# A change to a kernel

A Trainium2 kernel in raw Bass. Each change is traced through the code before it is run; then its result is given, and at the end why.

## The inputs

The reference program's inputs, by name, type and shape:

~~~text
L0_attn_x: float32 [4, 512, 128]
L0_attn_W: float32 [32, 128]
L0_attn_b: float32 [32]
L0_ffn_U1: float32 [128, 32]
L0_ffn_V1: float32 [32, 512]
L0_ffn_b1: float32 [512]
L0_ffn_U2: float32 [512, 32]
L0_ffn_V2: float32 [32, 128]
L0_ffn_b2: float32 [128]
L0_c: float32 [4, 128]
L0_wmod: float32 [128, 768]
L1_attn_Wa: float32 [128, 128]
L1_attn_ba: float32 [128]
L1_attn_Wb: float32 [128, 128]
L1_attn_bb: float32 [128]
L1_attn_Wc: float32 [128, 128]
L1_attn_bc: float32 [128]
L1_ffn_r1_w: float32 [64, 134]
L1_ffn_r1_b: float32 [64]
L1_ffn_r2_w: float32 [32, 64]
L1_ffn_w_up: float32 [32, 512, 128]
L1_ffn_w_down: float32 [32, 128, 256]
L1_ffn_a_up: float32 [16, 256, 128]
L1_ffn_a_down: float32 [16, 128, 128]
L1_c: float32 [4, 128]
L1_wmod: float32 [128, 768]
L2_attn_Wq: float32 [128, 1024]
L2_attn_Wk: float32 [128, 1024]
L2_attn_Wv: float32 [128, 1024]
L2_attn_Wo: float32 [1024, 128]
L2_attn_bo: float32 [128]
L2_ffn_W_r: float32 [128, 128]
L2_ffn_W_k: float32 [128, 128]
L2_ffn_W_v: float32 [128, 128]
L2_ffn_mu_r: float32 [128]
L2_ffn_mu_k: float32 [128]
L2_c: float32 [4, 128]
L2_wmod: float32 [128, 768]
L3_attn_wq: float32 [1024, 128]
L3_attn_wk: float32 [256, 128]
L3_attn_wv: float32 [256, 128]
L3_attn_wo: float32 [128, 1024]
L3_attn_q_norm_w: float32 [64]
L3_attn_k_norm_w: float32 [64]
L3_ffn_wqkv: float32 [2, 128, 1536]
L3_ffn_q_scale: float32 [2, 64]
L3_ffn_k_scale: float32 [2, 64]
L3_ffn_wo: float32 [2, 512, 128]
L3_ffn_ln_g: float32 [2, 128]
L3_ffn_ln_b: float32 [2, 128]
L3_ffn_w1: float32 [2, 128, 682]
L3_ffn_b1: float32 [2, 682]
L3_ffn_w2: float32 [2, 341, 128]
L3_ffn_b2: float32 [2, 128]
L3_c: float32 [4, 128]
L3_wmod: float32 [128, 768]
~~~

## The kernel

This version passes the check below. Parts that the changes do not touch are left out, as marked.

~~~python
from contextlib import ExitStack
import numpy as np
import concourse.bass as bass
from concourse import mybir
F32 = mybir.dt.float32
U32 = mybir.dt.uint32
ALU = mybir.AluOpType
ACT = mybir.ActivationFunctionType
AX_X = mybir.AxisListType.X
C = 128
B = 4
T = 512
N = B * T
PAD = 64
TP = PAD + T
# ... lines 16 to 22 left out
E = 32
CAP = int(1.25 * N / E)
# ... lines 25 to 27 left out
NBLK = T // 64
SHORT = 96
PAIRS = 8
UNROLL = 8
SWAP = [i ^ 1 for i in range(32)]
HID = int(C * 4 * 2 / 3)
# ... lines 34 to 41 left out
def adaln_blocks(nc, d, out):
    ctx = ExitStack()
    with ctx:
# ... lines 45 to 48 left out
        def tmp_sb(name, shape, dt=F32):
            return scope[0].enter_context(nc.sbuf_tensor(name, shape, dt))
# ... lines 51 to 54 left out
        def sem(name):
            if name not in sems:
                sems[name] = ctx.enter_context(nc.semaphore(name))
            return sems[name]
        pair = ctx.enter_context(nc.psum_tensor("pair", [128, 2, 512], F32))
        bank = [pair[:, i, :] for i in range(2)]
# ... lines 61 to 114 left out
        def hb(b):
            return h[:, b, PAD:TP]
# ... lines 117 to 157 left out
        def ln_pe(pe, k, before=None, behind_two=None, behind=None):
# ... lines 159 to 210 left out
        def ln_scaled(pool, k, b):
# ... lines 212 to 216 left out
            scale, bias = (scale1(k, b), shift(k, b)) if k < 8 else (v("ln_g", k - 8), v("ln_b", k - 8))
            nc.gpsimd.tensor_scalar(dst, ln_norm[:, n % 2, :], scale, bias, ALU.mult, ALU.add) \
# ... lines 219 to 232 left out
        def mod_dve(dve, bank_at, lo, hi):
            raw = bank_at[:, 24 * lo:24 * hi].rearrange("p (l i j b) -> p l i j b", i=2, j=3, b=B)
            into = mod[:, lo:hi, :, :].rearrange("p l (i j) b -> p l i j b", j=3)
            above, below = gate_above[:, lo:hi, :, :], gate_below[:, lo:hi, :, :]
            for l in range(hi - lo):
                nc.vector.tensor_copy(into[:, l, :, 0, :], raw[:, l, :, 0, :])
                last = nc.vector.tensor_scalar(into[:, l, :, 1, :], raw[:, l, :, 1, :], 1.0, None, ALU.add)
            last.then_inc(sem("mod_ready"), 1)
            for l in range(hi - lo):
# ... lines 242 to 245 left out
            for l in range(hi - lo):
# ... lines 247 to 250 left out
            for l in range(hi - lo):
                last = nc.vector.tensor_tensor(into[:, l, :, 2, :], above[:, l, :, :], below[:, l, :, :], ALU.add)
# ... lines 253 to 265 left out
        def htok_pe(pe, into, tokens):
            for i in range(TB):
                last = pe.transpose(into[:, 128 * i:128 * i + 128], tokens(i), ident[:, :])
            last.then_inc(sem("htok_raw"), 1)
        def conv_pe(pe):
# ... lines 271 to 287 left out
            for b in range(B):
# ... lines 289 to 294 left out
                last.then_inc(sem("pv_raw"), 1)
# ... lines 296 to 309 left out
        def conv_dve(dve):
# ... lines 311 to 321 left out
            for g in range(4):
                rows = slice(4 * g, 4 * g + 4)
# ... lines 324 to 336 left out
            for b in range(B):
                dve.wait_ge(sem("pv_raw"), b + 1)
# ... lines 339 to 347 left out
        def lr_pe(pe):
            def rank(b):
                pe.wait_ge(sem("h_ready"), 4 + b + 1)
                pe.matmul(bank[RANK_BANK[b]][:, :], lr_u1[:, :], hb(b), start=True, stop=True) \
                  .then_inc(sem("lr_p_raw"), 1)
            def up(b):
# ... lines 354 to 356 left out
                for f in range(FB):
                    lo = 32 * f
                    pe.matmul(bank[4 + f][:, :], lr_v1[lo:lo + 32, :], lr_p[lo:lo + 32, b, :],
# ... lines 360 to 429 left out
        def scan_pe(pe):
            pe.wait_ge(sem("ln_normed"), 12)
            for b in range(B):
# ... lines 433 to 435 left out
                for i in range(3):
                    pe.matmul(scan_banks(b)[i][:, :], scan_w[:, i, :], hb(b), start=True, stop=True) \
# ... lines 438 to 507 left out
        row = tmp_sb("row", [CAP, E])
# ... lines 509 to 534 left out
        def moe_pe(pe):
            pe.wait_ge(sem("moe_loaded"), 112)
            pe.wait_ge(sem("ln_normed"), 16)
            for b in range(B):
                pe.matmul(bank[b][0:64, :], r1_c[:, :], hb(b), start=True, stop=False)
# ... lines 540 to 634 left out
        def moe_tokens_act(act, b):
            htok_act(act, b, B, bank[4 + b])
            nc.scalar.activation(near_zero[:, b, :], hb(b), ACT.Abs).then_inc(sem("moe_magnitude"), 1)
# ... lines 638 to 665 left out
        def moe_stats_dve(dve, b):
            tiles = slice(TB * b, TB * b + TB)
# ... lines 668 to 678 left out
        def moe_dve(dve):
# ... lines 680 to 785 left out
            L(nc.vector.tensor_copy(row[:, :], bank[0][0:CAP, 0:E]))
            L(nc.vector.tensor_tensor(row[:, :], row[:, :], bank[0][0:CAP, E:2 * E], ALU.add))
            nc.vector.tensor_copy(row_from[:, :], row[:, :]).then_inc(sem("moe_rows"), 1)
            L(nc.vector.tensor_scalar(row_none[:, :], row[:, :], 0.0, 4.0 * N, ALU.is_equal, ALU.mult))
            L(nc.vector.tensor_tensor(row[:, :], row[:, :], row_none[:, :], ALU.add))
            nc.vector.tensor_copy(row_to[:, :], row[:, :]).then_inc(sem("moe_rows"), 1)
# ... lines 792 to 885 left out
        UNITS = B * PAIRS
# ... lines 887 to 890 left out
        FILLS = [[(0, 0, t) for t in range(4)], [(1, 0, t) for t in range(4)],
                 [(0, 1, 1), (0, 1, 2), (0, 1, 3), (0, 3, 3)], [(1, 1, 1), (1, 1, 2), (1, 1, 3), (1, 3, 3)],
                 [(0, 2, 2), (0, 2, 3), (1, 2, 2), (1, 2, 3)]]
        CHUNK_AT = {c: 128 * (4 * f + i) for f, fill in enumerate(FILLS) for i, c in enumerate(fill)}
# ... lines 895 to 899 left out
        softT = tmp_sb("softT", [128, len(FILLS) * 512])
        neg_max = tmp_sb("neg_max", [128, 2, 8])
# ... lines 902 to 905 left out
        def keys(t):
# ... lines 907 to 913 left out
        def att_project(pe, u, piece):
            b, p = divmod(u, PAIRS)
            if piece == 0 and p == 0:
                pe.wait_ge(sem("h_ready"), 16 + b + 1)
            if u or piece:
                pe.wait_ge(sem("proj_read"), 3 * u + piece)
            if piece < 2:
                last = pe.matmul(bank[0][:, :], att_w[:, p, piece, :], hb(b), start=True, stop=True)
# ... lines 922 to 926 left out
        def att_scores(pe, u, s):
# ... lines 928 to 931 left out
            if 3 * u + s >= 2:
                before, step = divmod(3 * u + s - 2, 3)
                pe.wait_ge(sem("s_exp"), 8 * before + STEP_END[step])
            for t, at in STEPS[s]:
                for hd in range(2):
                    lo = 64 * hd
                    last = pe.matmul(score_bank(u, s, hd)[:, at:at + keys(t)],
                                     q_rope[u % 2][lo:lo + 64, 128 * t:128 * t + 128],
                                     k_rope[u % 2][lo:lo + 64, 0:keys(t)], start=True, stop=True)
# ... lines 941 to 952 left out
        def att_values(pe, u, chunks):
            if chunks[0] == 0:
                if u:
                    pe.wait_ge(sem("pair_added"), added(u - 1))
                pe.wait_ge(sem("proj_read"), 3 * u + 3)
            for jc in chunks:
                pe.wait_ge(sem("pt_ready"), 5 * u + (2, 4, 5, 4)[jc])
                for hd in range(2):
                    lo, at = 64 * hd, CHUNK_AT[hd, jc, jc]
                    last = pe.matmul(bank[7][lo:lo + 64, 128 * jc:T], v_tok[u % 3][:, jc, lo:lo + 64],
                                     softT[:, at:at + T - 128 * jc], start=(jc == 0), stop=(jc == 2))
            if jc == 2:
                last.then_inc(sem("pv_raw"), 1)
# ... lines 966 to 985 left out
        def att_pe(pe):
            for u in range(-2, UNITS + 1):
                score, project, work, out = 0 <= u + 1 < UNITS, u + 2 < UNITS, 0 <= u < UNITS, u >= 1
                if score:
                    att_scores(pe, u + 1, 0)
                if project and u > -2:
# ... lines 992 to 1008 left out
                if project and u > -2:
# ... lines 1010 to 1016 left out
                if project:
# ... lines 1018 to 1026 left out
        def att_exps(act, u, s, hd):
            par = u % 2
            act.wait_ge(sem("s_max"), 8 * u + STEP_END[s] - (0 if hd else len(STEPS[s])))
            for t, at in STEPS[s]:
                n = stat_at(t, hd)
                nc.scalar.activation(soft[par][:, hd, TILE_AT[t]:TILE_AT[t] + keys(t)],
                                     score_bank(u, s, hd)[:, at:at + keys(t)], ACT.Exp, scale=-1.0,
                                     bias=neg_max[:, par, n:n + 1], accum_out=exp_sum[:, par, n:n + 1]) \
# ... lines 1035 to 1040 left out
        def att_act(act):
            def transposed(u, f):
                if f == 0 and u:
                    act.wait_ge(sem("pv_raw"), B + u)
                act.wait_ge(sem("pt_raw"), 5 * u + f + 1)
                nc.scalar.activation(softT[:, 512 * f:512 * f + 512], bank[5 + (5 * u + f) % 2][:, :], ACT.Copy) \
                  .then_inc(sem("pt_ready"), 1)
            def values(u):
                act.wait_ge(sem("proj_raw"), 3 * u + 3)
                if u >= 3:
                    act.wait_ge(sem("pv_raw"), B + u - 2)
                nc.scalar.activation(v_tok[u % 3][:, :, :], bank[0][:, :].rearrange("p (i c) -> p i c", i=TB),
                                     ACT.Copy).then_inc(sem("proj_read"), 1)
            def norm(u, hd, t):
                act.wait_ge(sem("s_inv"), 2 * u + 1)
                n = stat_at(t, hd)
                p = soft[u % 2][:, hd, TILE_AT[t]:TILE_AT[t] + keys(t)]
                return nc.scalar.activation(p, p, ACT.Copy, scale=exp_inv[:, u % 2, n:n + 1])
            for u in range(-2, UNITS + 1):
                score, project, work = 0 <= u + 1 < UNITS, u + 2 < UNITS, 0 <= u < UNITS
# ... lines 1061 to 1081 left out
                if project:
# ... lines 1083 to 1092 left out
        def att_rope(dve, u, piece):
            dve.wait_ge(sem("proj_raw"), 3 * u + piece + 1)
            if u:
                dve.wait_ge(sem("roped"), 4 * u - 2 + 2 * piece)
            nc.vector.tensor_tensor(rope_part[2 * piece][:, :], bank[0][:, :], rope_tab[:, 2 * piece, :], ALU.mult)
            nc.vector.stream_shuffle(rope_part[2 * piece + 1][:, :], bank[0][:, :], SWAP) \
              .then_inc(sem("proj_read"), 1)
        def att_maxes(dve, u, s, hd):
            dve.wait_ge(sem("s_raw"), 3 * u + s + 1)
            for t, at in STEPS[s]:
                n = stat_at(t, hd)
                sc = score_bank(u, s, hd)[:, at:at + keys(t)]
                nc.vector.tensor_tensor_reduce(sc, sc, att_mask[:, T - keys(t):T], -1.0, 3e38, ALU.add, ALU.min,
                                               neg_max[:, u % 2, n:n + 1]).then_inc(sem("s_max"), 1)
# ... lines 1107 to 1119 left out
        def att_dve(dve):
# ... lines 1121 to 1127 left out
            def norm(u, hd, t):
                dve.wait_ge(sem("s_inv"), 2 * u + (1 if t >= 2 else 2))
                n = stat_at(t, hd)
                p = soft[u % 2][:, hd, TILE_AT[t]:TILE_AT[t] + keys(t)]
                return nc.vector.tensor_scalar(p, p, exp_inv[:, u % 2, n:n + 1], None, ALU.mult)
            def heads(u):
                dve.wait_ge(sem("pv_raw"), B + u + 1)
# ... lines 1135 to 1137 left out
            def add(u):
                b = u // PAIRS
                if u % PAIRS == 0:
                    dve.wait_ge(sem("h_ready"), 16 + b + 1)
                    nc.vector.tensor_scalar(x[:, b, :], x[:, b, :], gate_bo[:, b:b + 1], None, ALU.add) \
                      .then_inc(sem("pair_added"), 1)
                dve.wait_ge(sem("att_out"), u + 1)
                dve.wait_ge(sem("pair_added"), added(u) - 1)
                nc.vector.scalar_tensor_tensor(x[:, b, :], bank[7][:, :], gate(4, b), x[:, b, :], ALU.mult, ALU.add) \
                  .then_inc(sem("pair_added"), 1)
            link(dve, "dve", nc.vector.tensor_scalar(gate_bo[:, :], mod[:, 2, 2, :], v("attn2_bo"), None, ALU.mult))
            for u in range(-2, UNITS + 1):
                score, project, out = 0 <= u + 1 < UNITS, u + 2 < UNITS, u >= 1
# ... lines 1151 to 1157 left out
                if project and u > -2:
# ... lines 1159 to 1164 left out
                if project and u > -2:
# ... lines 1166 to 1179 left out
        def att_pool(pool):
            def rope(u, piece):
                into = (q_rope, k_rope)[piece][u % 2]
                pool.wait_ge(sem("proj_read"), 3 * u + piece + 1)
                nc.gpsimd.tensor_tensor(rope_part[2 * piece + 1][:, :], rope_part[2 * piece + 1][:, :],
                                        rope_tab[:, 2 * piece + 1, :], ALU.mult).then_inc(sem("roped"), 1)
                if u >= 2:
                    pool.wait_ge(sem("s_raw"), 3 * u - 3)
                pool.wait_ge(sem("roped"), 4 * u + 2 * piece + 1)
                nc.gpsimd.tensor_tensor(into[:, :], rope_part[2 * piece][:, :], rope_part[2 * piece + 1][:, :],
# ... lines 1190 to 1200 left out
        shifted = tmp_sb("shifted", [C, B, TP])
# ... lines 1202 to 1204 left out
        under.append(scope[0])
        scope[0] = ExitStack()
        mix_move, mix_r = scaled_tab[:, 0:2, :], scaled_tab[:, 2:4, :]
        mix_k, mix_gate = shifted[:, 0:2, PAD:TP], shifted[:, 2:4, PAD:TP]
# ... lines 1209 to 1222 left out
        def mix_gates(act, b):
# ... lines 1224 to 1231 left out
            nc.scalar.activation(e, e, ACT.Exp, scale=-1.0).then_inc(sem("mix_gated"), 1)
# ... lines 1233 to 1235 left out
            nc.scalar.activation(below, below, ACT.Exp, scale=-1.0).then_inc(sem("mix_gated"), 1)
# ... lines 1237 to 1256 left out
              .then_inc(sem("x_ready"), 1)
        def mix_moves(pool, b):
            pool.wait_ge(sem("h_ready"), 20 + b + 1)
            if b >= 2:
                pool.wait_ge(sem("mix_in"), 2 * b - 2)
# ... lines 1262 to 1279 stand in the diff
                    "soft": [tmp_sb(f"win_soft{i}_{tag}", [128, NBLK, keys]) for i in range(2)],
                    "softT": tmp_sb(f"win_softT_{tag}", [128, NBLK * 128]),
                    "neg_max": tmp_sb(f"win_neg_max_{tag}", [128, 2, NBLK]),
                    "sum": tmp_sb(f"win_sum_{tag}", [128, 2, NBLK]),
                    "inv": tmp_sb(f"win_inv_{tag}", [128, 2, NBLK]),
                    "out": [tmp_sb(f"win_out{i}_{tag}", [128, T]) for i in range(2)],
                    "sq": tmp_sb(f"win_sq_{tag}", [128, 2, T]),
# ... lines 1287 to 1293 stand in the diff
        def side(hd, half):
            return hd ^ half
        def win_scores(pe, W, a, u, key_parts, mask=None):
            if u:
                pe.wait_ge(sem("win_exp"), W.at("win_exp", u))
            if mask is not None:
                for half in range(2):
                    for hd in range(2):
                        lo, to = 64 * hd, 64 * side(hd, half)
                        pe.matmul(bank[2 + half][to:to + 64, :], ident_bf[lo:lo + 64, lo:lo + 64],
                                  mask[lo:lo + 64, 512 * half:512 * half + 512], start=True, stop=True)
            for k in range(4):
                for n in range(len(key_parts(k))):
                    for half in range(2):
                        j = 4 * half + k
                        at, keys = key_parts(j)[n]
                        for hd in range(2):
                            lo, to = 64 * hd, 64 * side(hd, half)
                            src = keys(lo)
                            last = pe.matmul(bank[2 + half][to:to + 64, 128 * k + at:128 * k + at + src.shape[-1]],
                                             a["q"][u % 2][lo:lo + 64, 64 * j:64 * j + 64], src,
                                             start=mask is None, stop=True, skip_group_check=mask is not None)
# ... lines 1316 to 1341 stand in the diff
                j = 4 * half + k
                nc.scalar.activation(a["soft"][u % 2][:, j, :], bank[2 + half][:, 128 * k:128 * k + a["keys"]], ACT.Exp,
                                     bias=a["neg_max"][:, u % 2, j:j + 1],
                                     scale=1.0 if rq is None else rq[:, u % 2, j:j + 1]).then_inc(sem("win_exp"), 1)
        def win_transposed(act, W, a, u, half):
# ... lines 1347 to 1353 stand in the diff
        def win_sums(dve, W, a, u, half):
            js = slice(4 * half, 4 * half + 4)
            dve.wait_ge(sem("win_exp"), W.at("win_exp", u, 4 * half + 4))
            nc.vector.tensor_reduce(a["sum"][:, u % 2, js], a["soft"][u % 2][:, js, :], AX_X, ALU.add) \
              .then_inc(sem("win_summed"), 1)
        def win_inverse(dve, W, a, u, half):
            js = slice(4 * half, 4 * half + 4)
            dve.wait_ge(sem("win_summed"), W.at("win_summed", u, half + 1))
            nc.vector.reciprocal(a["inv"][:, u % 2, js], a["sum"][:, u % 2, js]).then_inc(sem("win_inv"), 1)
        def win_heads(dve, W, a, u):
# ... lines 1364 to 1370 stand in the diff
            add(u // W.pairs).then_inc(sem("pair_added"), 1)
        def win_divide(pool, W, a, u, half):
            js = slice(4 * half, 4 * half + 4)
            pool.wait_ge(sem("win_inv"), W.at("win_inv", u, half + 1))
            nc.gpsimd.tensor_tensor(a["soft"][u % 2][:, js, :], a["soft"][u % 2][:, js, :],
                                    a["inv"][:, u % 2, js].unsqueeze(2).to_broadcast([128, 4, a["keys"]]), ALU.mult) \
              .then_inc(sem("win_normed"), 1)
        next_block()
        kv_k = [tmp_sb(f"kv_k{i}", [128, B, TP]) for i in range(2)]
# ... lines 1380 to 1385 left out
        start = dict({m: 0 for m in PLAIN}, pv_raw=B + B * PAIRS, pair_added=B + B * PAIRS)
        W6 = Window(PAIRS * B, PAIRS, start, PLAIN)
# ... lines 1388 to 1391 left out
        def kv_key(pe, j):
# ... lines 1393 to 1397 left out
            pe.matmul(bank[(2, 6)[j % 2]][:, :], kv_w[:, 0, 128 * (j % 2):128 * (j % 2) + 128], hb(b),
# ... lines 1399 to 1419 left out
        def kv_root(act, j):
            act.wait_ge(sem("kv_ssq"), j + 1)
            nc.scalar.activation(kv_log[:, j % 2, :], bank[3][:, :], ACT.Ln, bias=rms_eps[:, 0:1],
                                 scale=1.0 / 64).then_inc(sem("kv_logged"), 1)
# ... lines 1424 to 1426 left out
            nc.scalar.activation(kv_rs[:, j % 2, :], kv_log[:, j % 2, :], ACT.Exp, scale=-0.5) \
# ... lines 1428 to 1433 left out
        def kv_scale(dve, j):
            dve.wait_ge(sem("kv_rs_ready"), j + 1)
            nc.vector.scalar_tensor_tensor(kv_k[j % 2][:, j // 2, PAD:TP], bank[(2, 6)[j % 2]][:, :], v("kn_w"),
# ... lines 1437 to 1491 left out
        def mid_dve(dve):
            link(dve, "dve", nc.vector.tensor_scalar(q_w8[:, :], v("qn_w"), 0.125, None, ALU.mult))
            for i in range(2):
                link(dve, "dve", nc.vector.memset(kv_k[i][:, :, 0:PAD], 0.0))
# ... lines 1496 to 1522 left out
        def alibi_pe(pe):
            pe.wait_ge(sem("ln_normed"), 28)
            pe.wait_ge(sem("x_ready"), 20)
            W, a = W6, A6
            def key_parts(u):
                b, p = divmod(u, PAIRS)
                return lambda j: [(0, lambda lo: kv_k[p % 2][lo:lo + 64, b, 64 * j + 128 - SHORT:64 * j + 128])]
            def project(u):
                if u >= 2:
                    pe.wait_ge(sem("win_q"), W.at("win_q", u, -1))
                pe.matmul(bank[5 * (u % 2)][:, :], alibi_wq[:, u % PAIRS, :], hb(u // PAIRS), start=True, stop=True) \
                  .then_inc(sem("win_proj"), 1)
            def square_sums(u):
                pe.wait_ge(sem("win_sq"), W.at("win_sq", u, 1))
                if u:
                    pe.wait_ge(sem("win_log"), W.at("win_log", u))
                else:
                    pe.wait_ge(sem("kv_v_read"), 4 * B)
                pe.matmul(bank[1][:, :], head_sum[:, :], a["sq"][:, u % 2, :], start=True, stop=True) \
                  .then_inc(sem("win_ssq"), 1)
            def scores(u):
                if u == 0:
                    pe.wait_ge(sem("kv_key"), 2 * B)
                pe.wait_ge(sem("win_q"), W.at("win_q", u, 1))
                win_scores(pe, W, a, u, key_parts(u))
            def transpose(u, half):
                win_transpose(pe, W, a, u, half)
# ... lines 1550 to 1553 left out
            for s in slots(W):
                left = W.units - s
# ... lines 1556 to 1558 left out
                if left == 2:
                    pe.wait_ge(sem("win_log"), W.after()["win_log"])
                    ln_variance(pe, 7, 0)
                on(W, output, s - 1)
                if left == 2:
                    pe.wait_ge(sem("win_q"), W.after()["win_q"])
                    ln_centred(pe, 7, 1)
                if left == 1:
                    ln_variance(pe, 7, 1)
                on(W, project, s + 3)
                on(W, values, s)
                if left == 3:
                    pe.wait_ge(sem("win_q"), W.at("win_q", W.units - 1))
                    ln_centred(pe, 7, 0)
                if left == 1:
# ... lines 1574 to 1578 left out
        def alibi_act(act):
            W, a = W6, A6
            def square(u):
                act.wait_ge(sem("win_proj"), W.at("win_proj", u, 1))
                if u >= 2:
                    act.wait_ge(sem("win_ssq"), W.at("win_ssq", u, -1))
                nc.scalar.activation(a["sq"][:, u % 2, :], bank[5 * (u % 2)][:, :], ACT.Square) \
                  .then_inc(sem("win_sq"), 1)
            def log(u):
                act.wait_ge(sem("win_ssq"), W.at("win_ssq", u, 1))
                nc.scalar.activation(a["log"][:, 0, :], bank[1][:, :], ACT.Ln, bias=rms_eps[:, 0:1],
                                     scale=1.0 / 64).then_inc(sem("win_log"), 1)
            def root(u):
                act.wait_ge(sem("win_log"), W.at("win_log", u, 1))
                if u:
                    act.wait_ge(sem("win_q"), W.at("win_q", u))
                nc.scalar.activation(a["rs"][:, 0, :], a["log"][:, 0, :], ACT.Exp, scale=-0.5) \
                  .then_inc(sem("win_rs"), 1)
# ... lines 1597 to 1600 left out
            for s in slots(W):
                left = W.units - s
# ... lines 1603 to 1606 left out
                if left == 2:
                    ln_squared(act, 7, 0)
                on(W, exps, s + 1, 0)
                on(W, square, s + 3)
                on(W, exps, s + 1, 1)
                if left == 2:
                    ln_root(act, 7, 0)
                    ln_squared(act, 7, 1)
                if left == 1:
# ... lines 1616 to 1620 left out
        def alibi_dve(dve):
            W, a = W6, A6
# ... lines 1623 to 1625 left out
            def bias(u, half):
                p, tiles, js = u % PAIRS, win_tiles(a, half), slice(4 * half, 4 * half + 4)
                dve.wait_ge(sem("win_s"), W.at("win_s", u, 1))
                nc.vector.scalar_tensor_tensor(tiles, alibi_rel[:, js, :], v(("slope", "slope_other")[half], p), tiles,
                                               ALU.mult, ALU.add).then_inc(sem("win_biased"), 1)
            def maxes(u, half):
                dve.wait_ge(sem("win_biased"), W.at("win_biased", u, half + 1))
                nc.vector.tensor_reduce(a["neg_max"][:, u % 2, 4 * half:4 * half + 4], win_tiles(a, half), AX_X, ALU.max,
                                        negate=True).then_inc(sem("win_max"), 1)
            def query(u):
                dve.wait_ge(sem("win_rs"), W.at("win_rs", u, 1))
                if u >= 2:
                    dve.wait_ge(sem("win_s"), W.at("win_s", u, -1))
                nc.vector.scalar_tensor_tensor(a["q"][u % 2][:, :], bank[5 * (u % 2)][:, :], q_w8[:, 0:1],
                                               a["rs"][:, 0, :], ALU.mult, ALU.mult).then_inc(sem("win_q"), 1)
            def heads(u):
                win_heads(dve, W, a, u)
            def add(u):
                win_add(dve, W, u, lambda b: nc.vector.scalar_tensor_tensor(
# ... lines 1645 to 1649 left out
            for s in slots(W):
                left = W.units - s
                on(W, heads, s - 1)
                if left < 2:
                    ln_normed(dve, 7, 1 - left)
                on(W, bias, s + 1, 0)
                on(W, maxes, s + 1, 0)
                on(W, bias, s + 1, 1)
                on(W, add, s - 1)
                on(W, maxes, s + 1, 1)
# ... lines 1660 to 1670 left out
        def alibi_pool(pool):
            for u in range(W6.units):
                win_divide(pool, W6, A6, u, 0)
                win_divide(pool, W6, A6, u, 1)
        def alibi_sp(sp):
            sp.wait_ge(sem("h_ready"), 17)
            sp.dma_start(kv_w[:, :, :], d["kv_w"]).then_inc(sem("kv_loaded"), 16)
            sp.dma_start(alibi_wq[:, :, :], d["alibi_wq"]).then_inc(sem("kv_loaded"), 16)
            sp.dma_start(alibi_wo[:, :, :], d["alibi_wo"]).then_inc(sem("kv_loaded"), 16)
            sp.dma_start(alibi_rel[:, :, :], d["alibi_rel"]).then_inc(sem("kv_loaded"), 16)
        next_block()
# ... lines 1682 to 1687 stand in the diff
        log_q = tmp_sb("log_q", [128, 2, NBLK // 2])
        rs_q = tmp_sb("rs_q", [128, NBLK])
        rq = tmp_sb("rq", [128, 2, NBLK])
        raw_max = tmp_sb("raw_max", [128, 2, NBLK])
        w1 = tmp_sb("w1", [C, 2, 2 * HID])
        w2 = tmp_sb("w2", [128, 2, 3, C])
        mlp_gelu = [tmp_sb(f"mlp_gelu{i}", [128, T]) for i in range(2)]
        mlp_hid = win_part[0:3]
        mlp_in = [htok[:, TB * b:TB * b + TB, :].rearrange("p j c -> p (j c)") for b in range(B)]
        qk_tab = rope_tab
# ... lines 1698 to 1704 stand in the diff
              .then_inc(sem("shifted"), 1)
        def scale_tables(dve, l):
            for j, name in enumerate(("q_scale", "q_scale_rot", "k_scale", "k_scale_rot")):
                link(dve, "dve", nc.vector.tensor_scalar(scaled_tab[:, j, :], qk_tab[:, j, :], v(name, l), None, ALU.mult))
        def local_pe(pe, l):
            W, a = layers[l], A7
            def tokens(b, lo, n):
                return shifted[:, b, PAD + lo:PAD + lo + n]
            def key_parts(u):
                k = win_k[u % 2]
                def parts(j):
                    if j % 2:
                        return [(0, lambda lo: k[lo:lo + 64, 64 * j:64 * j + 128])]
                    return [(0, lambda lo: k[lo:lo + 64, PAD + 64 * j:PAD + 64 * j + 64]),
                            (64, lambda lo: k[lo:lo + 64, 64 * j:64 * j + 64])]
                return parts
            def project(u, piece):
                b, p = divmod(u, LP)
                w = att_w[:, LP * l + p, piece, :]
                if piece == 0 and p == 0:
                    pe.wait_ge(sem("shifted"), 8 * l + b + 1)
                if piece == 0 and u:
                    pe.wait_ge(sem("win_log"), W.at("win_log", u, -1))
                elif piece == 0 and l:
# ... lines 1729 to 1740 stand in the diff
                    for t in range(TB):
                        last = pe.matmul(bank[5][:, 128 * t:128 * t + 128], tokens(b, 128 * t, 128), w,
                                         start=True, stop=True)
                last.then_inc(sem("win_proj"), 1)
            def query_sums(u):
                pe.wait_ge(sem("win_sq"), W.at("win_sq", u, 1))
                pe.wait_ge(sem("win_turned"), W.at("win_turned", u, 1))
                if u:
                    pe.wait_ge(sem("win_log"), W.at("win_log", u))
                for k in range(4):
                    for half in range(2):
                        for hd in range(2):
                            lo, to, j = 64 * hd, 64 * side(hd, half), 4 * half + k
                            last = pe.matmul(bank[half][to:to + 64, k:k + 1], a["sq"][lo:lo + 64, 0, 64 * j:64 * j + 64],
                                             head_sum[lo:lo + 64, lo:lo + 1], start=True, stop=True)
                last.then_inc(sem("win_ssq"), 1)
            def key_sums(u):
                pe.wait_ge(sem("win_sq"), W.at("win_sq", u, 2))
                pe.wait_ge(sem("win_log"), W.at("win_log", u, 1))
                pe.matmul(bank[1][:, :], head_sum[:, :], a["sq"][:, 1, :], start=True, stop=True) \
                  .then_inc(sem("win_ssq"), 1)
            def values_of(u, j):
                return v_odd[u % 3][:, j // 2, :] if j % 2 else v_even[u % 3][:, j // 2, :]
            def scores(u):
# ... lines 1765 to 1768 left out
                pe.wait_ge(sem("win_k"), W.at("win_k", u, 1))
                win_scores(pe, W, a, u, key_parts(u), mask_bf)
            def transpose(u, half):
                win_transpose(pe, W, a, u, half)
            def values(u):
                if l and u == 0:
                    pe.wait_ge(sem("mlp_added"), B)
                n = W.units * l + u
# ... lines 1777 to 1792 stand in the diff
                on(W, output, s - 1)
                if left == 2:
                    pe.wait_ge(sem("win_v_read"), W.after()["win_v_read"])
                    ln_centred(pe, k, 1)
# ... lines 1797 to 1803 stand in the diff
                if left == 1:
                    ln_centred(pe, k, 2)
            ln_variance(pe, k, 2)
        def local_act(act, l):
            W, a, k = layers[l], A7, 8 + l
            if l:
                nc.scalar.preload_act_table_set("natural_log_exp_and_others")
            def square(u, j):
                act.wait_ge(sem("win_proj"), W.at("win_proj", u, j + 1))
                if u:
                    act.wait_ge(sem("win_ssq"), W.at("win_ssq", u, j - 1))
                nc.scalar.activation(a["sq"][:, j, :], bank[5 * j][:, :], ACT.Square).then_inc(sem("win_sq"), 1)
            def query_log(u):
                act.wait_ge(sem("win_ssq"), W.at("win_ssq", u, 1))
                if u:
                    act.wait_ge(sem("win_rs"), W.at("win_rs", u))
                nc.scalar.activation(log_q[:, :, :], pair[:, :, 0:NBLK // 2], ACT.Ln, bias=tiny[:, 0:1],
                                     scale=2.0 ** 30).then_inc(sem("win_log"), 1)
            def query_root(u):
                act.wait_ge(sem("win_log"), W.at("win_log", u, 1))
                if u:
                    act.wait_ge(sem("win_rq"), W.at("win_rq", u))
                nc.scalar.activation(rs_q[:, :], log_q[:, :, :].rearrange("p h k -> p (h k)"), ACT.Exp, scale=-0.5,
                                     bias=ln_clip[:, 0:1]).then_inc(sem("win_rs"), 1)
            def key_log(u):
                act.wait_ge(sem("win_ssq"), W.at("win_ssq", u, 2))
                nc.scalar.activation(a["log"][:, 1, :], bank[1][:, :], ACT.Ln, bias=tiny[:, 0:1], scale=2.0 ** 30) \
                  .then_inc(sem("win_log"), 1)
            def key_root(u):
                act.wait_ge(sem("win_log"), W.at("win_log", u, 2))
                if u:
                    act.wait_ge(sem("win_k"), W.at("win_k", u))
                nc.scalar.activation(a["rs"][:, 1, :], a["log"][:, 1, :], ACT.Exp, scale=-0.5, bias=ln_clip[:, 0:1]) \
                  .then_inc(sem("win_rs"), 1)
            def take_values(u):
                act.wait_ge(sem("win_proj"), W.at("win_proj", u, 3))
                if u >= 3:
                    act.wait_ge(sem("pv_raw"), W.at("pv_raw", u, -2))
                tiles = bank[5][:, :].rearrange("p (i c) -> p i c", i=TB)
                nc.scalar.activation(v_odd[u % 3][:, :, :], tiles, ACT.Copy).then_inc(sem("win_v_read"), 1)
            def transposed(u, half):
                win_transposed(act, W, a, u, half)
            def exps(u, half):
# ... lines 1847 to 1865 stand in the diff
                if left == 1:
                    ln_root(act, k, 1)
                    ln_squared(act, k, 2)
            ln_root(act, k, 2)
            ln_squared(act, k, 3)
            ln_root(act, k, 3)
        def local_dve(dve, l):
            W, a, k = layers[l], A7, 8 + l
            def rotate(u, j):
                dve.wait_ge(sem("win_sq"), W.at("win_sq", u, j + 1))
                if u:
                    dve.wait_ge(sem("win_sum"), W.at("win_sum", u, 2 * j - 2))
                nc.vector.tensor_tensor(win_part[2 * j][:, :], bank[5 * j][:, :], scaled_tab[:, 2 * j, :], ALU.mult)
                nc.vector.stream_shuffle(win_part[2 * j + 1][:, :], bank[5 * j][:, :], SWAP).then_inc(sem("win_turned"), 1)
            def maxes(u, half):
# ... lines 1881 to 1927 stand in the diff
        def local_pool(pool, l):
            W, a = layers[l], A7
            def rotate(u, j):
                swapped = win_part[2 * j + 1][:, :]
                pool.wait_ge(sem("win_turned"), W.at("win_turned", u, j + 1))
                nc.gpsimd.tensor_tensor(swapped, swapped, scaled_tab[:, 2 * j + 1, :], ALU.mult) \
                  .then_inc(sem("win_sum"), 1)
# ... lines 1935 to 1941 stand in the diff
                if u >= 2:
                    pool.wait_ge(sem("win_exp"), W.at("win_exp", u - 1))
                nc.gpsimd.tensor_scalar(rq[:, u % 2, :], rs_q[:, :], 1e12, None, ALU.min).then_inc(sem("win_rq"), 1)
# ... lines 1945 to 1955 stand in the diff
                nc.gpsimd.memset(win_k[i][:, 0:PAD], 0.0).then_inc(sem("local_cleared"), 1)
                pool.wait_ge(sem("local_cleared"), i + 1)
            for i in range(3):
                nc.gpsimd.memset(v_even[i][64:128, 0, :], 0.0).then_inc(sem("local_cleared"), 1)
# ... lines 1960 to 1966 left out
        def local_sp(sp):
# ... lines 1968 to 1971 left out
            for l in range(2):
                W = layers[l]
                for u in range(W.units):
                    moved = sem(f"v_moved{(W.units * l + u) % 3}")
                    sp.wait_ge(sem("win_v_read"), W.at("win_v_read", u, 1))
# ... lines 1977 to 1982 left out
        def mlp_pe(pe, l):
            def up(f):
# ... lines 1985 to 1990 left out
                for half in range(2):
                    lo = HID * half + 128 * c
                    last = pe.matmul(up_bank(f, half)[0:n, :], w1[:, l, lo:lo + n], mlp_in[b], start=True, stop=True)
                last.then_inc(sem("up_raw"), 1)
            def down(f):
# ... lines 1996 to 2000 left out
                if c == 0 and b >= 2:
                    pe.wait_ge(sem("mlp_added"), B * l + b - 1)
# ... lines 2003 to 2023 left out
        def mlp_dve(dve, l, then):
            def update(b):
                dve.wait_ge(sem("mlp_hid_read"), 12 * l + 3 * b + 3)
                nc.vector.scalar_tensor_tensor(hb(b), down_bank(b)[:, :], v("b2", l), hb(b), ALU.add, ALU.add) \
                  .then_inc(sem("mlp_added"), 1)
                dve.wait_ge(sem("mlp_added"), B * l + b + 1)
# ... lines 2030 to 2043 left out
        def final_dve(dve, b):
            nc.vector.scalar_tensor_tensor(x[:, b, :], hb(b), gate(7, b), x[:, b, :], ALU.mult, ALU.add) \
# ... lines 2046 to 2085 left out
        def _(pool):
# ... lines 2087 to 2092 left out
            nc.gpsimd.memset(h[:, :, 0:PAD], 0.0)
# ... lines 2094 to 2187 left out
def _layouts(a):
# ... lines 2189 to 2249 left out
    def pairs(w):
# ... lines 2251 to 2304 left out
~~~

## The check

Each version is built for the chip and then run in the instruction-level simulator with its race detector on. The run must end, and the outputs must be finite and agree with the reference within bounds. A version can fail by a data race, a semaphore race, a deadlock, NaN or inf, wrong values, a read of memory that it has not written, or a refusal by the build. The simulator fills memory that was never written with NaN and refuses most reads of bytes that still belong to an earlier tile.

## Change 1, to the kernel above

~~~diff
--- before.py
+++ after.py
@@ -1262,18 +1262,26 @@
             nc.gpsimd.tensor_tensor(mix_move[:, b % 2, :], hb(b), hh(b, -1, T), ALU.subtract) \
               .then_inc(sem("mix_moved"), 1)
         class Window:
-            def __init__(self, units, pairs, start, per):
-                self.units, self.pairs, self.start, self.per = units, pairs, start, per
+            def __init__(self, units, pairs, start, per, summed=False):
+                self.units, self.pairs, self.start, self.per, self.summed = units, pairs, start, per, summed
+            def last(self, u):
+                return u % self.pairs == self.pairs - 1
+            def pv_bank(self):
+                return bank[4 if self.summed else 6]
+            def pt_bank(self, half):
+                return bank[7 if self.summed or half else 4]
             def at(self, name, u, k=0):
                 return self.start[name] + u * self.per[name] + k
+            def rows_at(self, u):
+                return self.start["row_added"] + u // self.pairs
             def after(self):
                 return {m: self.start[m] + self.units * c for m, c in self.per.items()}
         ROTATED = {"win_proj": 3, "win_sq": 2, "win_turned": 2, "win_ssq": 2, "win_log": 2, "win_rs": 2, "win_rq": 1,
                    "win_sum": 4, "win_q": 0, "win_k": 1, "win_v_read": 1, "win_s": 1, "win_biased": 2,
                    "win_max": 2, "win_exp": 8, "win_summed": 2, "win_inv": 2, "win_normed": 2, "win_pt": 2, "win_pt_read": 2,
-                   "pv_raw": 1, "win_pv_read": 1, "win_out": 1, "pair_added": 1}
+                   "pv_raw": 1, "win_pv_read": 1, "win_out": 1, "pair_added": 0}
         PLAIN = dict(ROTATED, win_proj=1, win_sq=1, win_turned=0, win_ssq=1, win_log=1, win_rs=1, win_rq=0, win_sum=0,
-                     win_q=1, win_k=0, win_v_read=0)
+                     win_q=1, win_k=0, win_v_read=0, pair_added=1)
         def win_alloc(tag, keys):
             return {"keys": keys,
                     "q": [tmp_sb(f"win_q{i}_{tag}", [128, T]) for i in range(2)],
@@ -1287,7 +1295,7 @@
                     "log": tmp_sb(f"win_log_{tag}", [128, 2, T]),
                     "rs": tmp_sb(f"win_rs_{tag}", [128, 2, T])}
         def slots(W):
-            return range(-3, W.units + 1)
+            return range(-4, W.units + 1)
         def on(W, step, u, *rest):
             if 0 <= u < W.units:
                 step(u, *rest)
@@ -1316,26 +1324,33 @@
             last.then_inc(sem("win_s"), 1)
         def win_transpose(pe, W, a, u, half):
             pe.wait_ge(sem("win_normed"), W.at("win_normed", u, half + 1))
-            if u:
+            if W.summed and (u or half):
+                pe.wait_ge(sem("win_pt_read"), W.at("win_pt_read", u, half))
+            elif u:
                 pe.wait_ge(sem("win_pt_read"), W.at("win_pt_read", u, half - 1))
             for k in range(4):
-                last = pe.transpose(bank[4 + 3 * half][0:a["keys"], 128 * k:128 * k + 128],
+                last = pe.transpose(W.pt_bank(half)[0:a["keys"], 128 * k:128 * k + 128],
                                     a["soft"][u % 2][:, 4 * half + k, :], ident[:, :])
             last.then_inc(sem("win_pt"), 1)
         def win_values(pe, W, a, u, values_of):
-            if u:
+            if u and W.summed:
+                pe.wait_ge(sem("win_pv_read"), W.at("win_pv_read", u))
+            elif u:
                 pe.wait_ge(sem("pair_added"), W.at("pair_added", u))
             for half in range(2):
                 pe.wait_ge(sem("win_pt_read"), W.at("win_pt_read", u, half + 1))
                 for j in range(4 * half, 4 * half + 4):
                     for hd in range(2):
                         lo, at = 64 * hd, 128 * j + 64 * side(hd, half)
-                        last = pe.matmul(bank[6][lo:lo + 64, 64 * j:64 * j + 64], values_of(u, j)[:, lo:lo + 64],
+                        last = pe.matmul(W.pv_bank()[lo:lo + 64, 64 * j:64 * j + 64], values_of(u, j)[:, lo:lo + 64],
                                          a["softT"][0:a["keys"], at:at + 64], start=True, stop=True)
             last.then_inc(sem("pv_raw"), 1)
         def win_output(pe, W, a, u, wo):
             pe.wait_ge(sem("win_pv_read"), W.at("win_pv_read", u, 1))
-            pe.matmul(bank[6][:, :], wo, a["out"][u % 2][:, :], start=True, stop=True).then_inc(sem("win_out"), 1)
+            if W.summed and u and u % W.pairs == 0:
+                pe.wait_ge(sem("row_added"), W.rows_at(u))
+            pe.matmul(bank[6][:, :], wo, a["out"][u % 2][:, :], start=not W.summed or u % W.pairs == 0,
+                      stop=not W.summed or W.last(u)).then_inc(sem("win_out"), 1)
         def win_exps(act, W, a, u, half, rq=None):
             act.wait_ge(sem("win_max"), W.at("win_max", u, half + 1))
             for k in range(4):
@@ -1347,7 +1362,7 @@
             if u and half == 0:
                 act.wait_ge(sem("pv_raw"), W.at("pv_raw", u))
             act.wait_ge(sem("win_pt"), W.at("win_pt", u, half + 1))
-            nc.scalar.activation(a["softT"][0:a["keys"], 512 * half:512 * half + 512], bank[4 + 3 * half][0:a["keys"], :],
+            nc.scalar.activation(a["softT"][0:a["keys"], 512 * half:512 * half + 512], W.pt_bank(half)[0:a["keys"], :],
                                  ACT.Copy).then_inc(sem("win_pt_read"), 1)
         def win_tiles(a, half):
             return bank[2 + half][:, :].rearrange("p (j k) -> p j k", j=4)[:, :, 0:a["keys"]]
@@ -1364,7 +1379,7 @@
             dve.wait_ge(sem("pv_raw"), W.at("pv_raw", u, 1))
             if u >= 2:
                 dve.wait_ge(sem("win_out"), W.at("win_out", u, -1))
-            nc.vector.tensor_copy(a["out"][u % 2][:, :], bank[6][:, :]).then_inc(sem("win_pv_read"), 1)
+            nc.vector.tensor_copy(a["out"][u % 2][:, :], W.pv_bank()[:, :]).then_inc(sem("win_pv_read"), 1)
         def win_add(dve, W, u, add):
             dve.wait_ge(sem("win_out"), W.at("win_out", u, 1))
             dve.wait_ge(sem("pair_added"), W.at("pair_added", u))
@@ -1682,6 +1697,7 @@
         LP = 4
         A7 = win_alloc("local", 128)
         win_part = [tmp_sb(f"win_part{i}", [128, T]) for i in range(4)]
+        k_turned = tmp_sb("k_turned", [128, T])
         win_k = [tmp_sb(f"win_k{i}", [128, TP]) for i in range(2)]
         v_odd = [tmp_sb(f"v_odd{i}", [128, TB, 128]) for i in range(3)]
         v_even = [tmp_sb(f"v_even{i}", [128, TB, 128]) for i in range(3)]
@@ -1698,7 +1714,8 @@
         mask_in = htok[:, 0:NBLK, :].rearrange("p j k -> p (j k)")
         layers = []
         for l in range(2):
-            layers.append(Window(LP * B, LP, (layers[-1] if l else W6).after(), ROTATED))
+            before = dict((layers[-1] if l else W6).after(), row_added=B * l)
+            layers.append(Window(LP * B, LP, before, ROTATED, summed=True))
         def shift_dve(dve, b):
             nc.vector.tensor_copy(shifted[0:64, b, PAD:TP], h[0:64, b, PAD:TP])
             nc.vector.tensor_copy(shifted[64:128, b, PAD:TP], h[64:128, b, PAD - 1:TP - 1]) \
@@ -1729,12 +1746,14 @@
                     pe.wait_ge(sem("mlp_added"), 3)
                 elif piece == 0:
                     pe.wait_ge(sem("ln_normed"), 31)
-                if piece == 1 and u:
-                    pe.wait_ge(sem("win_v_read"), W.at("win_v_read", u))
+                if piece == 1 and u >= 2:
+                    pe.wait_ge(sem("win_v_read"), W.at("win_v_read", u, -1))
+                elif piece == 1 and u:
+                    pe.wait_ge(sem("win_turned"), W.at("win_turned", u))
                 elif piece == 1:
                     pe.wait_ge(sem("ln_normed"), 32 + 4 * l)
                 if piece == 2:
-                    pe.wait_ge(sem("win_turned"), W.at("win_turned", u, 2))
+                    pe.wait_ge(sem("win_turned"), W.at("win_turned", min(u + 1, W.units - 1), 2))
                 if piece < 2:
                     last = pe.matmul(bank[5 * piece][:, :], w, tokens(b, 0, T), start=True, stop=True)
                 else:
@@ -1777,16 +1796,19 @@
                 pe.wait_ge(sem(f"v_moved{n % 3}"), 32 * (n // 3 + 1))
                 win_values(pe, W, a, u, values_of)
             def output(u):
+                if l and u == 0:
+                    pe.wait_ge(sem("mlp_added"), B)
                 win_output(pe, W, a, u, att_wo[:, LP * l + u % LP, :])
             k = 8 + l
             for s in slots(W):
                 left = W.units - s
                 on(W, scores, s + 1)
+                on(W, query_sums, s + 3)
                 on(W, transpose, s, 0)
-                on(W, project, s + 2, 1)
-                on(W, query_sums, s + 2)
+                on(W, project, s + 3, 1)
                 on(W, transpose, s, 1)
-                on(W, key_sums, s + 2)
+                on(W, project, s + 4, 0)
+                on(W, key_sums, s + 3)
                 if left == 2:
                     pe.wait_ge(sem("win_log"), W.after()["win_log"])
                     ln_variance(pe, k, 0)
@@ -1797,7 +1819,6 @@
                 if left == 1:
                     ln_variance(pe, k, 1)
                 on(W, project, s + 2, 2)
-                on(W, project, s + 3, 0)
                 on(W, values, s)
                 if left == 3:
                     ln_centred(pe, k, 0)
@@ -1847,19 +1868,19 @@
                 win_exps(act, W, a, u, half, rq)
             for s in slots(W):
                 left = W.units - s
+                on(W, query_log, s + 3)
                 on(W, transposed, s, 0)
-                on(W, square, s + 2, 1)
-                on(W, query_log, s + 2)
+                on(W, square, s + 3, 1)
                 on(W, transposed, s, 1)
                 if left == 2:
                     ln_squared(act, k, 0)
                 on(W, exps, s + 1, 0)
+                on(W, square, s + 4, 0)
                 on(W, exps, s + 1, 1)
-                on(W, key_log, s + 2)
-                on(W, key_root, s + 2)
-                on(W, square, s + 3, 0)
+                on(W, key_log, s + 3)
+                on(W, key_root, s + 3)
                 on(W, take_values, s + 2)
-                on(W, query_root, s + 2)
+                on(W, query_root, s + 3)
                 if left == 2:
                     ln_root(act, k, 0)
                     ln_squared(act, k, 1)
@@ -1881,47 +1902,49 @@
                 dve.wait_ge(sem("win_s"), W.at("win_s", u, 1))
                 nc.vector.tensor_reduce(raw_max[:, u % 2, 4 * half:4 * half + 4], win_tiles(a, half), AX_X, ALU.max,
                                         negate=True).then_inc(sem("win_biased"), 1)
-            def scaled_maxes(u, half):
-                js = slice(4 * half, 4 * half + 4)
+            def scaled_maxes(u):
                 dve.wait_ge(sem("win_rq"), W.at("win_rq", u, 1))
-                dve.wait_ge(sem("win_biased"), W.at("win_biased", u, half + 1))
-                nc.vector.tensor_tensor(a["neg_max"][:, u % 2, js], raw_max[:, u % 2, js], rq[:, u % 2, js], ALU.mult) \
-                  .then_inc(sem("win_max"), 1)
+                dve.wait_ge(sem("win_biased"), W.at("win_biased", u, 2))
+                nc.vector.tensor_tensor(a["neg_max"][:, u % 2, :], raw_max[:, u % 2, :], rq[:, u % 2, :], ALU.mult) \
+                  .then_inc(sem("win_max"), 2)
             def key(u):
                 dve.wait_ge(sem("win_sum"), W.at("win_sum", u, 4))
                 dve.wait_ge(sem("win_rs"), W.at("win_rs", u, 1))
                 if u >= 2:
                     dve.wait_ge(sem("win_s"), W.at("win_s", u, -1))
-                nc.vector.scalar_tensor_tensor(win_k[u % 2][:, PAD:TP], a["rs"][:, 1, :], 1e12, win_part[2][:, :],
+                nc.vector.scalar_tensor_tensor(win_k[u % 2][:, PAD:TP], a["rs"][:, 1, :], 1e12, k_turned[:, :],
                                                ALU.min, ALU.mult).then_inc(sem("win_k"), 1)
             def heads(u):
                 win_heads(dve, W, a, u)
             def add(u):
-                win_add(dve, W, u, lambda b: nc.vector.tensor_tensor(hb(b), hb(b), bank[6][:, :], ALU.add))
+                if W.last(u):
+                    dve.wait_ge(sem("win_out"), W.at("win_out", u, 1))
+                    row = hb(u // LP)
+                    nc.vector.tensor_tensor(row, row, bank[6][:, :], ALU.add).then_inc(sem("row_added"), 1)
             def sums(u, half):
                 win_sums(dve, W, a, u, half)
             def inverse(u, half):
                 win_inverse(dve, W, a, u, half)
             for s in slots(W):
                 left = W.units - s
-                on(W, rotate, s + 2, 0)
+                on(W, rotate, s + 3, 0)
                 on(W, maxes, s + 1, 0)
+                on(W, maxes, s + 1, 1)
+                on(W, scaled_maxes, s + 1)
                 on(W, heads, s - 1)
                 if left < 2:
                     ln_normed(dve, k, 1 - left)
-                on(W, maxes, s + 1, 1)
-                on(W, scaled_maxes, s + 1, 0)
-                on(W, scaled_maxes, s + 1, 1)
-                on(W, rotate, s + 2, 1)
+                on(W, rotate, s + 3, 1)
+                on(W, key, s + 2)
                 if 2 <= left < 5:
+                    dve.wait_ge(sem("row_added"), B * l + 4 - left + 1)
                     shift_dve(dve, 4 - left)
+                on(W, add, s - 1)
                 on(W, sums, s + 1, 0)
-                on(W, add, s - 1)
                 on(W, inverse, s + 1, 0)
                 on(W, sums, s + 1, 1)
                 on(W, inverse, s + 1, 1)
-                on(W, key, s + 2)
-            dve.wait_ge(sem("pair_added"), W.after()["pair_added"])
+            dve.wait_ge(sem("row_added"), B * l + B)
             shift_dve(dve, 3)
             ln_normed(dve, k, 2)
             ln_normed(dve, k, 3)
@@ -1935,7 +1958,9 @@
                 pool.wait_ge(sem("win_sum"), W.at("win_sum", u, 2 * j + 1))
                 if j == 0 and u >= 2:
                     pool.wait_ge(sem("win_s"), W.at("win_s", u, -1))
-                into = win_part[2] if j else a["q"][u % 2]
+                if j and u:
+                    pool.wait_ge(sem("win_k"), W.at("win_k", u))
+                into = k_turned if j else a["q"][u % 2]
                 nc.gpsimd.tensor_tensor(into[:, :], win_part[2 * j][:, :], swapped, ALU.add).then_inc(sem("win_sum"), 1)
             def scale(u):
                 pool.wait_ge(sem("win_rs"), W.at("win_rs", u, 2))
@@ -1945,11 +1970,11 @@
             def divide(u, half):
                 win_divide(pool, W, a, u, half)
             for s in slots(W):
-                on(W, rotate, s + 2, 0)
-                on(W, rotate, s + 2, 1)
+                on(W, rotate, s + 3, 0)
+                on(W, rotate, s + 3, 1)
                 on(W, divide, s + 1, 0)
                 on(W, divide, s + 1, 1)
-                on(W, scale, s + 2)
+                on(W, scale, s + 3)
         def clear_pool(pool):
             pool.wait_ge(sem("pair_added"), W6.after()["pair_added"])
             for i in range(2):
~~~

### Trace

**Step 1. Hunks in order.**
- `Window`: new flag `summed`, plus `last`, `pv_bank` (bank 4 or 6), `pt_bank` (bank 7 for summed) and `rows_at`. `pair_added` becomes 0 per unit in `ROTATED` and 1 in `PLAIN`.
- `slots`: starts at -4 instead of -3.
- `win_transpose`, `win_transposed`: both halves use bank 7 for summed windows, with a wait on `win_pt_read`.
- `win_values`, `win_heads`: bank 4 for summed windows, with a wait on `win_pv_read`.
- `win_output`: accumulates over 4 pairs in bank 6, with a wait on `row_added`.
- New buffer `k_turned`, [128, 512] fp32, 2 KiB per partition.
- `layers`: a `row_added` start of 0 or 4, and `summed=True`.
- `project`: new waits for pieces 1 and 2.
- `local_pe` order: query_sums s+3, project(·,1) s+3, project(·,0) s+4, key_sums s+3, project(·,2) still s+2.
- `local_act`: query_log, square(·,1), key_log and the roots at s+3; square(·,0) at s+4.
- `local_dve`: rotate at s+3, one `scaled_maxes` with an increment of 2, `key` reads `k_turned`, `add` runs once per row.
- `local_pool`: rotate and scale at s+3, with a wait on `win_k` before writing `k_turned`.

**Step 2. Window counts.** Layer 0 starts from `W6.after()`, and `before` adds `row_added=0`. Layer 1 takes `layers[0].after()` with `row_added=4`. `after` walks only `per`, which has no `row_added`, so no key is missing. `pair_added` stays constant through the local layers, and `clear_pool` uses `W6.after()`, which still counts 1 per unit through `PLAIN`. These agree.

**Step 3. Slot -4 for the alibi window.** Printed steps reach at most s+3, which is -1 at s = -4, so `on` skips them. `left` is units + 4, which matches none of the tests for 1, 2 or 3. Lines 1556 to 1558 and others in those loops are left out, so nothing is claimed about them.

**Step 4. Accumulation in bank 6.** Does one group survive four pairs? Output(0) has `start` true, outputs 1 to 3 have it false, and output(4) has it true. Before output(4), PE waits for `row_added` >= start + 1, which `add(3)` gives after reading bank 6. The values matmuls, each with `start=True`, now go to bank 4, so they do not clear bank 6's bits; the Trainium skill's PSUM page limits the clear to the output's own bank. Between outputs of a row no printed local step writes bank 6. The banks used by `ln_variance` and `ln_centred` are not printed.

**Step 5. Bank 7 for both halves.** Transpose(0,1) waits for `win_pt_read` >= start + 1, the read of half 0. Transpose(1,0) waits for start + 2. Values(u) waits for both reads. For bank 4, values(u) waits for `win_pv_read` at start + u, the copy made by heads(u-1). Each overwrite follows its read.

**Step 6. `win_max` by 2.** Exps(u,0) waits for 2u+1 and exps(u,1) for 2u+2; the single increment takes the count from 2u to 2u+2. Before it, `win_rq` for unit u follows `win_exp` at(u-1), so all exps of u-2 have read `neg_max[u%2]`. The Trainium skill lists compute semaphores as incrementing by 1; whether a step of 2 is refused is not settled by the printed lines.

**Step 7. Order of `win_proj` increments.** All three pieces increment one semaphore, and `ROTATED` gives it 3 per unit. Waits of the form at(u, j+1) therefore assume the order (u,0), (u,1), (u,2). Does the new PE order keep that? With start taken as 0:
- s = -4: project(0,0), count 1.
- s = -3: query_sums(0), project(0,1) count 2, project(1,0) count 3, key_sums(0). project(-1,2) is skipped.
- s = -2: query_sums(1), project(1,1) count 4, project(2,0) count 5, key_sums(1), project(0,2) count 6.
- s = -1: project(2,1) count 7, project(3,0) count 8, project(1,2) count 9.

The order is now (0,0), (0,1), (1,0), (1,1), (2,0), (0,2). Project(1,0) is the third increment, where it used to be the fourth.

**Step 8. Who waits on those counts.** The untouched line in `square` is `act.wait_ge(sem("win_proj"), W.at("win_proj", u, j + 1))`. Square(0,0) needs 1 and square(0,1) needs 2; both are met properly. Square(1,0) needs 3·1 + 0 + 1 = 4, yet its own projection yields only 3. The fourth increment is project(1,1), in PE slot -2.

Can PE reach project(1,1)? In slot -2, scores(-1) is skipped and `on(W, query_sums, s + 3)` comes first, as query_sums(1). Its first wait is `pe.wait_ge(sem("win_sq"), W.at("win_sq", u, 1))`, that is 2·1 + 1 = 3. The first two squares are (0,0) and (0,1); the third is square(1,0).

**Step 9. Closing the cycle.** On ScalarE, slot -4 issues square(0,0). Slot -3 issues query_log(0), square(0,1), then square(1,0) through `on(W, square, s + 4, 0)`. It waits for `win_proj` >= 4, which only PE's project(1,1) can supply. PE stands earlier in its own queue, at query_sums(1), waiting for `win_sq` >= 3, which only square(1,0) can supply. Each engine's stream waits in order, so neither passes its wait.

Could another increment help? The only printed `win_proj` increment in this layer is the one ending `project`, and project(0,2) comes later still on PE. `win_sq` increments only in `square` during this layer, and its start is what the alibi units leave. If alibi's total had missed its constant, the passing version's waits would not have lined up either; alibi's `project` and `square` give one each per unit, matching `PLAIN`. The cycle stands on every schedule.

**Step 10. Steps before the stall.** Query_sums(0) needs `win_sq` 1 and `win_turned` 1, supplied by square(0,0) and rotate(0,0), whose `win_sq` wait is also 1. Project(1,0) waits for `win_log` at(1,-1) = 1, which is query_log(0), so bank 0 is free. Key_sums(0) needs `win_sq` 2 and `win_log` 1. None overlaps an unread bank. Pool's rotate(0,1) writes `k_turned` before DVE's key(0) reads it, by `win_sum` 4.

**Step 11. Later places.** take_values(0) waits for `win_proj` 3, which project(1,0) would meet before project(0,2), so it would read bank 5 too early. On ScalarE it lies in slot -2, behind the blocked square(1,0), so it is never reached. `k_turned` adds 2 KiB; the total cannot be formed from the printed lines.

**Step 12. Weighing.** Two faults come from the same reordering: the PE and ScalarE cycle, certain and first met at unit 1 of layer 0, and the early take_values, which lies behind it. The increment of 2 and the space growth are minor doubts about the build. The forecast is that the run stops with PE at query_sums(1) and ScalarE at square(1,0).

Verdict before the run: it deadlocks (chance of passing: 3 in 100).

### Result

The version deadlocked.

~~~text
DeadlockException: Deadlock detected!
simulate(): machine quiescent with 9 timeline(s) still parked — deadlock:
  Core 0: ACT waits for PE, PE waits for ACT.
  Core 0: ACT is stuck at I-4049 (EventSemaphore, just before kernel.py:1836): win_proj (Sem212) is 35 and must be >= 36. PE I-14374 (Matmult, kernel.py:1758) would add 1, but comes 17 instructions after I-14356, where PE is stuck; 92 more instructions would add to it.
  Core 0: PE is stuck at I-14356 (EventSemaphore, just before kernel.py:1773): win_sq (Sem213) is 34 and must be >= 35. ACT I-4050 (Activation, kernel.py:1836) would add 1, but comes 1 instruction after I-4049, where ACT is stuck; 61 more instructions would add to it.
  Core 0: SP is stuck at I-159 (DMACopy, kernel.py:2002): win_v_read (Sem135) is 0 and must be >= 1. ACT I-4072 (Activation, kernel.py:1864) would add 1, but comes 14 instructions after I-4049, where ACT is stuck; 31 more instructions would add to it.
  Core 0: DVE is stuck at I-8247 (EventSemaphore, just before kernel.py:1899): win_sq (Sem213) is 34 and must be >= 35. ACT I-4050 (Activation, kernel.py:1836) would add 1, but comes 1 instruction after I-4049, where ACT is stuck; 61 more instructions would add to it.
  Core 0: PL is stuck at I-1054 (TensorScalarPtr, kernel.py:1969): win_rs (Sem165) is 32 and must be >= 34. ACT I-4054 (Activation, kernel.py:1857)
~~~

## Trying a fix

Steps 7 to 9, and 11, found it. With start 32, ACT's `win_proj` 35 >= 36 is square(1,0); PE's `win_sq` 34 >= 35 is query_sums(1). PL's entry is cut. Pieces 0 and 1 need one ordered count, piece 2 another; locally idle `win_q` serves.

~~~diff
--- before.py
+++ after.py
@@ -1277,6 +1277,6 @@
             def after(self):
                 return {m: self.start[m] + self.units * c for m, c in self.per.items()}
-        ROTATED = {"win_proj": 3, "win_sq": 2, "win_turned": 2, "win_ssq": 2, "win_log": 2, "win_rs": 2, "win_rq": 1,
-                   "win_sum": 4, "win_q": 0, "win_k": 1, "win_v_read": 1, "win_s": 1, "win_biased": 2,
+        ROTATED = {"win_proj": 2, "win_sq": 2, "win_turned": 2, "win_ssq": 2, "win_log": 2, "win_rs": 2, "win_rq": 1,
+                   "win_sum": 4, "win_q": 1, "win_k": 1, "win_v_read": 1, "win_s": 1, "win_biased": 2,
                    "win_max": 2, "win_exp": 8, "win_summed": 2, "win_inv": 2, "win_normed": 2, "win_pt": 2, "win_pt_read": 2,
                    "pv_raw": 1, "win_pv_read": 1, "win_out": 1, "pair_added": 0}
@@ -1761,5 +1761,5 @@
                         last = pe.matmul(bank[5][:, 128 * t:128 * t + 128], tokens(b, 128 * t, 128), w,
                                          start=True, stop=True)
-                last.then_inc(sem("win_proj"), 1)
+                last.then_inc(sem("win_proj" if piece < 2 else "win_q"), 1)
             def query_sums(u):
                 pe.wait_ge(sem("win_sq"), W.at("win_sq", u, 1))
@@ -1858,5 +1858,5 @@
                   .then_inc(sem("win_rs"), 1)
             def take_values(u):
-                act.wait_ge(sem("win_proj"), W.at("win_proj", u, 3))
+                act.wait_ge(sem("win_q"), W.at("win_q", u, 1))
                 if u >= 3:
                     act.wait_ge(sem("pv_raw"), W.at("pv_raw", u, -2))
~~~

Pieces 0 and 1 run as (0,0), (0,1), (1,0), (1,1), so two counts per unit match each square, and take_values follows its own project(u,2). `PLAIN` already overrides both counts. PE waits for alibi's last `win_q` before its own increments, so reuse should not race. The bank 5 and `k_turned` waits recount well. The risks are left-out lines: the banks of the ln steps, waits that still name `pair_added`, and the handoff to the MLP. Chance of passing: 77 in 100.

The patched version passed the check.

The pass confirms the recount of `win_proj` and the reuse of `win_q`, which the try called idle although left-out lines could have used it; the patched version was not run on a chip. The patch cures the fault: the moved slots stay, no wait is added, and take_values now waits for its own project(u,2). It gives up only the clear meaning of `win_q`, which now counts value projections locally.

## Why change 1 failed

The deciding rule comes from the code: a wait for a position count on a shared semaphore does its work only if the increment it means is among those counted and none of those counted has to come after the wait itself. Before the change, all three pieces of a unit preceded the next unit's piece 0, so `W.at("win_proj", u, j + 1)` named the right projection. A chip would hang too, since both queues wait on counts that only the other can raise (not run).

The trace in hindsight. Steps 7 to 9 decided it, and they hold once the start left by the alibi units is added to their counts.

Step 11 is right that the count of take_values(0) would be met by project(1,0), but the early read that it draws from this, and that step 12 repeats, does not follow. In ScalarE's slot -2, square(2,0) comes ahead of take_values(0) and waits for start + 7, which project(2,1) supplies only after project(0,2). The count was wrong but hidden: mending the counts of `square` alone would have exposed the early read. The patched version does not have the wrong count, because that wait moved to `win_q`, which project(u,2) alone raises in the printed local steps.

The pass also settles, for build and simulator only, the increment of 2 in step 6, the space for `k_turned` in step 11, and step 4's doubt about the unprinted banks of `ln_variance` and `ln_centred`.

To carry over. When one kind of step is moved to another pipeline slot while its siblings on the same counting semaphore stay, list the producer's increments in issue order from the first slot until the pattern repeats, and through the last slots. For every wait of the form start + u·per + k, check that the increment it means is among those counted, and that none of those counted has to come after the wait.
